# A change to a kernel

A Trainium2 kernel in raw Bass. Each change is traced through the code before it is run; then its result is given, and at the end why.

## The inputs

The reference program's inputs, by name, type and shape:

~~~text
L0_attn_x: float32 [8, 1024, 256]
L0_attn_w_down_q: float32 [128, 256]
L0_attn_w_down_kv: float32 [128, 256]
L0_attn_w_up_q: float32 [1024, 128]
L0_attn_w_up_k: float32 [1024, 128]
L0_attn_w_up_v: float32 [1024, 128]
L0_attn_w_out: float32 [256, 1024]
L0_attn_ln_scale: float32 [256]
L0_attn_ln_bias: float32 [256]
L0_ffn_gate_W: float32 [256, 8]
L0_ffn_W1: float32 [8, 256, 128]
L0_ffn_b1: float32 [8, 128]
L0_ffn_W2: float32 [8, 128, 256]
L0_ffn_b2: float32 [8, 256]
L0_ffn_Ws1: float32 [256, 128]
L0_ffn_bs1: float32 [128]
L0_ffn_Ws2: float32 [128, 256]
L0_ffn_bs2: float32 [256]
L0_ffn_route_scale: float32 []
~~~

## The kernel

This version passes the check below. Parts that the changes do not touch are left out, as marked.

~~~python
import concourse.bass as bass
from concourse import mybir
from contextlib import ExitStack
class Once:
    def __init__(self, eng):
        self.eng, self.seen = eng, {}
    def wait_ge(self, sem, value):
        if self.seen.get(sem.name, 0) < value:
            self.eng.wait_ge(sem, value)
            self.seen[sem.name] = value
class Signal:
    def __init__(self, sem, by=1, begun=0):
        self.sem, self.by, self.at, self.n = sem, by, {}, begun
    def expect(self, keys):
        for key in keys:
            self.n += self.by
            self.at[key if isinstance(key, tuple) else (key,)] = self.n
        return self
    def __call__(self, *key):
        return self.sem, self.at[key]
    def past(self, *key):
        return self.sem, self.at.get(key, 0)
class Banks:
    def __init__(self, n, uses):
        self.of = {use: i % n for i, use in enumerate(uses)}
        self.before = {use: uses[i - n] if i >= n else None for i, use in enumerate(uses)}
def macaron_kernel(nc, a, out):
    fp32, fp32r, bf16 = mybir.dt.float32, mybir.dt.float32r, mybir.dt.bfloat16
    ALU, ACT, AX = mybir.AluOpType, mybir.ActivationFunctionType, mybir.AxisListType
    NB, S, D = 8, 1024, 256
    T = S // 128
    E, H = 8, 128
    NE = E + 1
    G = 2 * E + 1
    GK = 32 + G
    GF0 = 64
    NP = 8
    GP = 2
    NPT = 6
    NAT = 4
    NH = 4
    NX = 3
    EPS = 1e-5
    SCALE = 0.125
    BIG = 3.0e38
    LAG = 3
    AHEAD = 3
    def rows(x, b):
        return x[b * S:(b + 1) * S, :].rearrange("(i p) d -> p i d", p=128)
    x1 = nc.dram_tensor("x1", [NB * S, D], fp32, kind="Internal").ap()
    x2 = nc.dram_tensor("x2", [NB * S, D], fp32, kind="Internal").ap()
    ctx = ExitStack()
    X0 = ctx.enter_context(nc.sbuf_tensor("X0", [128, T, D], fp32))
    Y0 = ctx.enter_context(nc.sbuf_tensor("Y0", [128, T, D], fp32))
    XS = ctx.enter_context(nc.sbuf_tensor("XS", [128, T, D], fp32))
    ident = ctx.enter_context(nc.sbuf_tensor("ident", [128, 128], fp32))
    lns = ctx.enter_context(nc.sbuf_tensor("lns", [128, 4], fp32))
    WD = [ctx.enter_context(nc.sbuf_tensor(x, [128, 2 * 128], fp32)) for x in ("WDq", "WDkv")]
    WU = [ctx.enter_context(nc.sbuf_tensor(x, [128, S], fp32)) for x in ("WQ", "WK")]
    gWp = ctx.enter_context(nc.sbuf_tensor("gWp", [128, 2, 128], fp32r))
    b2s = ctx.enter_context(nc.sbuf_tensor("b2s", [GK, D], fp32r))
    sel, desc = (ctx.enter_context(nc.sbuf_tensor(x, [n, E], fp32)) for x, n in (("sel", 2 * E), ("desc", 128)))
    rsc, b1 = (ctx.enter_context(nc.sbuf_tensor(x, [128, n], fp32)) for x, n in (("rsc", 1), ("b1", NE)))
    ahead = Signal(ctx.enter_context(nc.semaphore("ahead")), 16).expect(range(5))
    def once():
        return [("stats", i) for i in range(4)] + [("spread", 0), None, None] + [("norm", i) for i in range(4)]
    counts = {}
    def ffn(tag, src, dst, second, held):
        with ExitStack() as local:
            def sb(name, shape, dt):
                return local.enter_context(nc.sbuf_tensor(tag + name, shape, dt))
            def sig(name, by=1):
                before = counts.get(name)
                counts[name] = now = Signal(before.sem if before else ctx.enter_context(nc.semaphore("f" + name)), by,
                                            before.n if before else 0)
                return now
            W2h, W2l = sb("W2h", [128, NE * D], fp32r), sb("W2l", [128, NE * D], fp32r)
            W1h, W1l = sb("W1h", [128, NE, 2, H], fp32r), sb("W1l", [128, NE, 2, H], fp32r)
            gWf = sb("gWf", [128, 2 * E], fp32)
            LT = sb("LT", [2 * E, S], fp32)
            GB = [sb(f"GB{i}", [128, E, 512], fp32) for i in range(2)]
            W1f, W2f = (g[:, :, :].rearrange("p e n -> p (e n)")[:, 0:NE * 2 * H] for g in GB)
            b2f = sb("b2f", [GK, D], fp32)
            XB = [X0, XS, sb("XB2", [128, T, D], fp32)]
            XH = [sb(f"XH{i}", [128, 2, S], fp32r) for i in range(2)]
            XL = [sb(f"XL{i}", [128, 2, S], fp32r) for i in range(2)]
            ST, MV, RS = sb("ST", [128, T, 6], fp32), sb("MV", [128, T, 2], fp32), sb("RS", [128, T], fp32)
            HALF = sb("HALF", [128, T], fp32)
            EG, SC = sb("EG", [128, T * E], fp32), sb("SC", [128, T, E], fp32)
# ... lines 90 to 92 left out
            DN, WA, WB = sb("DN", [128, T], fp32), sb("WA", [128, T], fp32), sb("WB", [128, T], fp32)
            GF = sb("GF", [128, T, E], fp32)
            G2 = sb("G2", [128, T, GF0 + E], fp32r)
            GT = [sb(f"GT{i}", [GK, S], fp32r) for i in range(2)]
            GR = [sb(f"GR{i}", [GF0 + E, S], fp32) for i in range(2)]
            GD = [nc.dram_tensor(f"{tag}GD{i}", [E, S], fp32, kind="Internal").ap() for i in range(2)]
            HB = [sb(f"HB{i}", [128, 512], fp32) for i in range(NH)]
            GF32 = [sb(f"GF32{i}", [128, 512], fp32) for i in range(NH)]
            GH = [sb(f"GH{i}", [128, 512], fp32r) for i in range(NH)]
            GL = [sb(f"GL{i}", [128, 512], fp32r) for i in range(NH)]
            PO = local.enter_context(nc.psum_tensor(tag + "PO", [128, 1024], fp32))
            PS = [local.enter_context(nc.psum_tensor(f"{tag}PS{i}", [128, 512], fp32)) for i in range(2)]
            PM = [local.enter_context(nc.psum_tensor(f"{tag}PM{i}", [128, 512], fp32)) for i in range(4)]
            units = [(b, t, e) for b in range(NB) for t in range(2) for e in range(NE)]
            N = len(units)
            last_unit = {b: 18 * b + 17 for b in range(NB)}
            def prepare(b):
                normed = [s and (s[0], b, 0, s[1]) for s in once()] if b or not second else []
                picks = [("pick", b, i) for i in range(8)]
                return (normed + [None] + [("turn", b, t, c) for t in range(2) for c in range(2)] + [None]
                        + [("logit", b, t) for t in range(2)] + [None, ("choose", b)] + picks
                        + [None] * 4 + [("gates", b)])
            def after():
                again = [s and (s[0], NB, r, s[1]) for r in range(2) for s in once()]
                return [None] * (2 * LAG + 2) + [("next", 0), None, None] + again if not second else []
            order, first = [], prepare(0)
# ... lines 119 to 121 left out
            for n in range(N + LAG):
                if n < N:
                    b, t, e = units[n]
                    if t == 0 and e == 0:
                        order += ready
                        ready = prepare(b + 1) if b + 1 < NB else after()
# ... lines 128 to 139 left out
            def named(*names):
                return [step for step in order if step[0] in names]
# ... lines 142 to 149 left out
            dve_w = sig("wd").expect(["w1"])
            stats = sig("stats").expect([s[1:3] for s in named("spread")])
            means = sig("means").expect([s[1:3] for s in named("spread")])
            scales = sig("scales", 2).expect([s[1:3] for s in named("spread")])
            normed = sig("normed").expect([s[1:3] for s in named("norm") if s[3] == 3])
            turned, high, low = (sig(x).expect([s[1:] for s in named("turn")]) for x in ("turned", "high", "low"))
            logits, logit_out = sig("logits").expect(halves), sig("logito").expect(halves)
            lined, sigm, picked = sig("lined").expect(batches), sig("sigm").expect(batches), sig("picked", 26).expect(batches)
            gate_t, gate_out = sig("gatet").expect(halves), sig("gateo", 2).expect(halves)
            landed = [sig(f"gd{t}", 16).expect(batches) for t in range(2)]
            spread = [[sig(f"gb{t}{e}", 16).expect(batches) for e in range(E)] for t in range(2)]
            upped, acted = sig("up").expect(range(N)), sig("acted").expect(range(N))
            gated = sig("gated").expect([n for n in range(N) if units[n][2] < E])
# ... lines 163 to 166 left out
            def gate_ready(n):
                return gated(n) if units[n][2] < E else acted(n)
# ... lines 169 to 172 left out
            def freed(use):
                if use[0] == "turn":
                    return low(*use[1:])
                if use[0] == "up":
                    return acted(use[1])
                if use[0] == "logit":
                    return logit_out(*use[1:])
                if use[0] == "choose":
                    return sigm(use[1])
                return gate_out(use[1], use[2])
            def tensor(pe):
                def take(ring, use):
                    if ring.before[use]:
                        pe.wait_ge(*freed(ring.before[use]))
                    return ring.of[use]
                for step in order:
# ... lines 189 to 239 left out
                    elif name == "down":
# ... lines 241 to 245 left out
                        for i in range(4):
                            o, tok = PO[:, i * D:(i + 1) * D], slice(i * 128, (i + 1) * 128)
                            if n and e == 0 and i % 2 == 0:
                                before = units[n - 1]
                                pe.wait_ge(*added(before[0], before[1], i // 2))
                            pe.eng.matmul(o, GH[n % NH][:, tok], W2h[:, cols], start=e == 0 and i % 2 == 0, stop=False,
                                          skip_group_check=True)
                            pe.eng.matmul(o, GH[n % NH][:, tok], W2l[:, cols], start=False, stop=False, skip_group_check=True)
# ... lines 254 to 319 left out
            def vector(dve):
                def then(ins):
                    ins.then_inc(picked.sem)
                    then.done += 1
                    dve.wait_ge(picked.sem, then.done)
                then.done = picked(0)[1] - 26
                def wide_of(x):
                    return x[:, :].unsqueeze(2).broadcast_to([128, T, E])
                descending = desc[:, :].unsqueeze(1).broadcast_to([128, T, E])
                for step in order:
# ... lines 330 to 335 left out
                    elif name in ("stats", "spread", "norm"):
                        _, b, r, i = step
                        X = Y0 if r else X0 if b == NB else XB[b % NX]
                        if name == "stats":
                            if b == NB:
                                dve.wait_ge(*(normed(NB, 0) if r else fetched(0)))
# ... lines 342 to 345 left out
                            if i == 3:
                                ins.then_inc(stats.sem)
                        elif name == "spread":
                            dve.wait_ge(*stats(b, r))
                            for k in range(T):
                                ins = dve.eng.bn_aggr(MV[:, k, :], ST[:, k, :])
# ... lines 352 to 414 left out
                    elif name == "gate":
                        n = step[1]
                        b, t, e = units[n]
                        if e < E:
                            dve.wait_ge(*acted(n))
                            dve.wait_ge(*spread[t][e](b))
                            dve.wait_ge(*low_h.past(n - NH))
                            dve.eng.tensor_tensor(GF32[n % NH][:, :], HB[n % NH][:, :], GB[t][:, e, :],
# ... lines 423 to 433 left out
            def gpsimd(pool):
# ... lines 435 to 447 left out
                for step in order:
                    name = step[0]
                    if name == "spread":
                        _, b, r, _ = step
                        pool.wait_ge(*means(b, r))
                        pool.eng.tensor_scalar(RS[:, :], MV[:, :, 1], EPS, None, ALU.add).then_inc(scales.sem)
                        pool.wait_ge(scales.sem, scales(b, r)[1] - 1)
                        pool.eng.tensor_tensor(RS[:, :], RS[:, :], HALF[:, :], ALU.pow).then_inc(scales.sem)
                    elif name == "w2":
                        pool.wait_ge(*act_w("w2"))
                        pool.wait_ge(*seconds("w2"))
                        if not second:
                            pool.eng.tensor_tensor(b2s[32:GK, :], b2f[32:GK, :], b2s[32:GK, :], ALU.subtract).then_inc(pool_w.sem)
                            pool.wait_ge(*pool_w("b2"))
                        pool.eng.tensor_tensor(W2l[:, :], W2f, W2h[:, :], ALU.subtract).then_inc(pool_w.sem)
                        pool.wait_ge(*pool_w("w2"))
                    elif name == "split":
                        n = step[1]
                        pool.wait_ge(*high_h(n))
                        pool.wait_ge(*downed.past(n - NH))
                        pool.eng.tensor_tensor(GL[n % NH][:, :], GF32[n % NH][:, :], GH[n % NH][:, :],
                                               ALU.subtract).then_inc(low_h.sem)
            def sync(sp):
                def load(b):
                    sp.wait_ge(*stored[b % NX].past(b - NX))
                    sp.eng.dma_start(XB[b % NX][:, :, :], rows(src, b)).then_inc(loaded[b % NX].sem, 16)
                if not second:
                    load(0)
                    for x, name in ((ident, "ident"), (gWf, "gate"), (sel, "sel"), (rsc, "rs"), (desc, "desc"), (b1, "b1")):
                        sp.eng.dma_start(x[:, :], a[name]).then_inc(small.sem, 16)
                sp.eng.dma_start(W1f, a["W1"]).then_inc(firsts.sem, 16)
                if not second:
                    sp.eng.dma_start(b2f[:, :], a["b2"]).then_inc(seconds.sem, 16)
                sp.eng.dma_start(W2f, a["W2"]).then_inc(seconds.sem, 16)
                for sem, count in held:
                    sp.wait_ge(sem, count)
                for b in range(1, NX):
                    load(b)
                for step in order:
                    name = step[0]
                    if name == "gates":
                        _, b = step
                        for t in range(2):
                            sl = slice(t * 512, (t + 1) * 512)
                            if b == 0:
                                sp.wait_ge(*(pool_w("w2") if t else dve_w("w1")))
                            sp.wait_ge(gate_out.sem, gate_out(b, t)[1] - 1)
                            for e in range(E):
                                sp.wait_ge(*spread[t][e].past(b - 2))
                            sp.eng.dma_start(GD[b % 2][:, sl], GR[b % 2][GF0:GF0 + E, sl]).then_inc(landed[t].sem, 16)
                        for t in range(2):
                            sl = slice(t * 512, (t + 1) * 512)
                            sp.wait_ge(*landed[t](b))
                            for e in range(E):
                                if b:
                                    sp.wait_ge(*gated(18 * (b - 1) + 9 * t + e))
                                line = GD[b % 2][e:e + 1, sl].broadcast_to([128, 512])
                                sp.eng.dma_start(GB[t][:, e, :], line).then_inc(spread[t][e].sem, 16)
                    elif name == "down":
                        b, t, e = units[step[1]]
                        if t == 1 and e == NE - 1:
                            sp.wait_ge(*added(b, 1, 1))
                            sp.eng.dma_start(rows(dst, b), XB[b % NX][:, :, :]).then_inc(stored[b % NX].sem, 16)
                            if b + NX < NB:
                                load(b + NX)
                    elif name == "next":
                        for x, source in ((lns, "ln"), (WD[0], "wdq"), (WD[1], "wdkv"), (WU[0], "wq"), (WU[1], "wk")):
                            sp.eng.dma_start(x[:, :], a[source]).then_inc(ahead.sem, 16)
                        sp.wait_ge(*stored[0](0))
                        sp.wait_ge(*stored[(NB - 2) % NX](NB - 2))
                        sp.eng.dma_start(X0[:, :, :], rows(dst, 0)).then_inc(fetched.sem, 16)
                for b in range(NB - NX, NB - 1 if not second else NB):
                    sp.wait_ge(*stored[b % NX](b))
            launch(tensor, scalar, vector, gpsimd, sync)
            return [stored[(NB - 1) % NX](NB - 1)]
    def launch(tensor, scalar, vector, gpsimd, sync):
        with nc.Block() as block:
            @block.tensor
            def _(eng):
                tensor(Once(eng))
            @block.scalar
            def _(eng):
                scalar(Once(eng))
            @block.vector
            def _(eng):
                vector(Once(eng))
            @block.gpsimd
            def _(eng):
                gpsimd(Once(eng))
            @block.sync
            def _(eng):
                sync(Once(eng))
    def attention(src, dst, held):
        with ExitStack() as local:
            def sb(name, shape, dt):
                return local.enter_context(nc.sbuf_tensor("at" + name, shape, dt))
            def sig(name, by=1):
                return Signal(ctx.enter_context(nc.semaphore("at" + name)), by)
            WV, WO = sb("WV", [128, S], fp32), sb("WO", [128, NP * D], fp32)
            COS, SIN = sb("COS", [128, S], fp32), sb("SIN", [128, S], fp32)
            ones = sb("ones", [128, 64], fp32)
            XB, Y = [X0, XS], Y0
            ST, MV, RS = sb("ST", [128, T, 6], fp32), sb("MV", [128, T, 2], fp32), sb("RS", [128, T], fp32)
            HALF, NG = sb("HALF", [128, T], fp32), sb("NG", [128, T], fp32)
            A, B = sb("A", [128, 2 * T], fp32), sb("B", [128, 2 * T], fp32)
            C = [[sb(f"CQ{i}", [128, S], fp32), sb(f"CKV{i}", [128, S], fp32)] for i in range(2)]
            HT = sb("HT", [128, 2, 512], fp32)
            U = sb("U", [128, 2, S], fp32)
            R = [sb(f"R{i}", [128, 512], fp32) for i in range(2)]
            VT = [sb(f"VT{i}", [128, 512], fp32) for i in range(2)]
            QH, QL, KH, KL = ([sb(f"{x}{i}", [128, S], fp32r) for i in range(2)] for x in ("QH", "QL", "KH", "KL"))
            SH = [sb(f"SH{t}", [128, 2, 512], fp32) for t in range(2)]
            V = [sb(f"V{i}", [128, T, 128], fp32) for i in range(2)]
            PT = [sb(f"PT{i}", [128, 2, 512], fp32) for i in range(NPT)]
            R, VT = R + [PT[1][:, h, :] for h in range(2)], VT + [PT[2][:, h, :] for h in range(2)]
            ACC = [sb(f"ACC{i}", [128, 2, 512], fp32) for i in range(3)]
            RSUM, RQ = [sb(f"RSUM{i}", [128, S], fp32) for i in range(2)], sb("RQ", [128, 2, 16], fp32)
            RI = sb("RI", [128, 16], fp32)
            RD = [nc.dram_tensor(f"atRD{i}", [2, S], fp32, kind="Internal").ap() for i in range(2)]
            AT = sb("AT", [128, NAT, S], fp32)
            NM = sb("NM", [128, 2, 2, 4, 2], fp32)
            MC, ML = sb("MC", [128, 2, 2, 4], fp32), [sb(f"ML{t}", [8, 128], fp32) for t in range(2)]
            MD = [nc.dram_tensor(f"atMD{i}", [2, 2 * 512], fp32, kind="Internal").ap() for i in range(2)]
            PO = local.enter_context(nc.psum_tensor("atPO", [128, 512], fp32))
            PS = [local.enter_context(nc.psum_tensor(f"atPS{i}", [128, 2, 512], fp32)) for i in range(3)]
            OT = local.enter_context(nc.psum_tensor("atOT", [128, 512], fp32))
            HI = [slice(0, 64), slice(64, 128)]
            NN = NB * NP
            PER = 8
            begin, early, late, end = ((0, 0), {}), ((0, 1), {}), ((1, 0), {}), ((1, 1), {})
            def at(table, m, period, *steps):
                (tick, _), steps_of = table
                steps_of.setdefault(2 * (PER * (m - 1) + period) + tick, []).extend(steps)
            TURNS = [(-21, late), (-20, late), (-17, early), (-17, late), (-9, early), (-9, late), (-8, early), (-8, late)]
            for m in range(NN):
                b, p = divmod(m, NP)
                if p == 0:
                    names = ("turn", "latent")
                    uses = [(name, b, t, i) for t in range(2) for name in names for i in range(2)]
                    if b == 0:
                        uses = [(name, b, t, i) for name in names for t in range(2) for i in range(2)]
                    for (period, table), use in zip(TURNS, uses):
                        at(table if b else early, m, period if b else -7, use)
                    if b:
                        for i in range(4):
                            at(end, m, -40 + i, ("stats", b, i))
                        for k in range(T):
                            at(end, m, -33 + k, ("norm", b, k))
                        at(end, m, -36, ("spread", b))
                for k, (i, t) in enumerate(((0, 0), (1, 0), (1, 1), (0, 1))):
                    at(early, m, k - 6, ("raise", m, i, t))
                    at(end, m, k - 5, ("rotate", m, i, t))
                at(end, m, -1, ("high", m, 1))
                at(early, m, 0, ("high", m, 0))
                at(end, m, 0, ("klow", m))
                at(early, m, 1, ("value", m, 0))
                at(end, m, 1, ("qlow", m))
                at(early, m, 6, ("value", m, 1))
                for t in range(2):
                    at(begin, m, 5 + 4 * t, ("minus", m, t))
                    at(late, m, 5 + 4 * t, ("row", m, t))
                    at(early, m, 6 + 4 * t, ("shift", m, t))
                    at(late, m, 14 + 4 * t, ("sum", m, t))
                if m < NN - 1:
                    at(end, m, 19, ("invert", m))
                    at(end, m, 20, ("inverse", m))
                    at(end, m, 21, ("broadcast", m))
                    at(begin, m, 23, ("divide", m, 0), ("divide", m, 1))
                if p % GP == GP - 1:
                    for u, (period, table) in enumerate([(24, early), (24, late), (27, late), (28, late)]):
                        at(table, m, period, ("outward", m, u))
                if p == NP - 1:
                    for u, period in enumerate((25, 26, 28, 30)):
                        at(end, m, period, ("store", b, u))
                        if b + 2 < NB:
                            at(end, m, period + 3 - u // 2, ("load", b + 2, u))
            at(end, NN - 4, 0, ("next", 0))
            for i in range(4):
                at(end, NN - 4, 3 + i, ("stats", NB, i))
            for k in range(T):
                at(end, NN - 4, 10 + k, ("norm", NB, k))
            at(end, NN - 4, 7, ("spread", NB))
            def tile(name, x):
                n, r = divmod(x, 2 * T)
                return [(name, n, r // T, r % T)] if 0 <= n < NN else []
            def most_of(x):
                n, r = divmod(x + 14, 2 * T)
                return [("most", n, r // 2, r % 2)] if 0 <= n < NN else []
            def others_of(x):
                return [step for (tick, _), table in (begin, early, late, end) if tick == x % 2 for step in table.pop(x, [])]
            order = []
            for x in range(-42, 2 * PER * (NN + 4), 3):
                order += tile("score", x) + most_of(x) + tile("fill", x + 2) + tile("score", x + 1)
                order += others_of(x) + tile("attend", x - 1)
                order += [step for step in tile("gather", x - 1) if step[3] % 4 and step[1:3] + (step[3] // 4,) != (NN - 1, 1, 1)]
                order += most_of(x + 1) + tile("score", x + 2) + most_of(x + 2)
                if x % T == T - 1:
                    order += tile("fill", x + 3) + tile("attend", x) + others_of(x + 1) + tile("fill", x + 4) + tile("attend", x + 1)
                else:
                    order += tile("fill", x + 3) + others_of(x + 1) + tile("fill", x + 4) + tile("attend", x) + tile("attend", x + 1)
                order += [step for i in range(2) for step in tile("gather", x + i)
                          if step[3] % 4 and step[1:3] + (step[3] // 4,) != (NN - 1, 1, 1)] + others_of(x + 2)
            assert not any(table for _, table in (begin, early, late, end))
            def events(*names):
                return [step[1:] for step in order if step[0] in names]
            def filler(n, t, j):
                x = (2 * n + t) * T + j
                return 2 if x % 3 == 2 else x % 2
            SEQ = {(0, 0): 0, (1, 0): 1, (1, 1): 2, (0, 1): 3}
            def swap_of(n, i, t):
                at_ = SEQ[i, t]
                before = [x for x, y in SEQ.items() if y == (at_ - 2) % 4][0]
                if n == 0:
                    return at_, None
                if n == 1 and at_ < 2:
                    return at_, (0, *[x for x, y in SEQ.items() if y == at_][0])
                return at_ % 2, (n, *before) if at_ >= 2 else (n - 1, *before)
            heads, halves = [(n,) for n in range(NN)], [(n, t) for n in range(NN) for t in range(2)]
            ups, outs = sig("w1", 16).expect(range(2)), sig("w2", 16).expect(range(2))
            loaded = [sig(f"ld{u}", 16).expect(range(1, NB)) for u in range(4)]
            stored = [sig(f"st{u}", 16).expect(range(NB)) for u in range(4)]
            made = sig("made").expect(range(2))
            stats, means = (sig(x).expect(events("spread")) for x in ("stats", "means"))
            scales = sig("scales").expect([(b, k) for b, in events("spread") for k in range(11 if b < NB else 4)])
            normed = sig("normed").expect(events("spread"))
            fetched = sig("fetched", 16).expect(range(1))
            turned, hidden = (sig(x).expect(events("turn")) for x in ("turned", "hidden"))
            latent, latent_out = (sig(x).expect(events("latent")) for x in ("latent", "latento"))
            raised, raw, cosine = (sig(x).expect(events("raise")) for x in ("raised", "raw", "cosine"))
            swapped = [sig(f"swap{k}", 32).expect([s for s in events("raise") if swap_of(*s)[0] == k]) for k in range(4)]
            rotated = sig("rotated").expect(events("rotate"))
            high = sig("high").expect(events("high"))
            qlow, klow = (sig(x).expect(events(x)) for x in ("qlow", "klow"))
            valued, value_out = (sig(x).expect(events("value")) for x in ("valued", "valueo"))
            most, most_out = (sig(x).expect(events("most")) for x in ("most", "mosto"))
            minus = sig("minus").expect(halves)
            row, row_out = sig("row").expect(halves), sig("rowo").expect(halves)
            written = sig("written", 16).expect(halves)
            shift = [sig(f"shift{t}", 16).expect(heads) for t in range(2)]
            filled = [sig(f"filled{i}").expect([s for s in events("fill") if filler(*s) == i]) for i in range(3)]
            score, grown = (sig(x).expect(events("score")) for x in ("score", "grown"))
            attended, attend_out = sig("attended").expect(events("attend")), sig("attendo").expect(halves)
            gathered = sig("gathered").expect(events("gather"))
            summed, sum_out = sig("sum").expect(halves), sig("sumo").expect(halves)
            columns, inverse, lines = sig("columns", 64).expect(heads), sig("inverse", 2).expect(heads), sig("lines", 32).expect(heads)
            broadcast = sig("broadcast", 32).expect(heads)
            ended = sig("ended").expect([(t, x) for t in range(2) for x in ("inverse", "divided")])
            divided = sig("divided").expect(halves)
            outward, added = (sig(x).expect(events("outward")) for x in ("outward", "added"))
            def group(n):
                return n - n % GP + GP - 1
            def acc(n, t, half):
                return (2 * (2 * n + t) + half) % 3
            def summed_before(n, t, half):
                use = 2 * (2 * n + t) + half - 3
                return summed.past(use // 4, use // 2 % 2)
            def earlier(n, t, j, by):
                k = (2 * n + t) * T + j - by
                return (k // T // 2, k // T % 2, k % T) if k >= 0 else None
            others = [s for s in order if s[0] in ("turn", "latent", "raise", "value", "row", "sum", "outward")]
            first = others[:12]
            assert [s[0] for s in first] == ["turn"] * 4 + ["latent"] * 4 + ["raise"] * 4
            room = {use: PS[i // 2 % 3][:, i % 2, :] for i, use in enumerate(first)}
            other_before = dict(zip(first[6:], first))
            other_before.update(zip(others[13:-4], others[12:]))
            room.update({use: PS[i // 2][:, i % 2, :] for i, use in enumerate(others[-4:])})
            assert others[-4:] == [("outward", NN - 1, u) for u in range(4)]
            def place(use):
                return room.get(use, OT[:, :])
            def buffer(b, t):
                return PT[0] if (b, t) == (0, 1) else HT
            FREED = {"turn": hidden, "latent": latent_out, "raise": cosine, "value": value_out,
                     "row": row_out, "outward": added,
                     "sum": lambda n, t: sum_out(n, t) if n < NN - 1 else ended(t, "inverse")}
            ring = Banks(3, [s for s in order if s[0] in ("score", "most")])
            def tensor(pe):
                def free(use):
                    before = other_before.get(use)
                    if before:
                        pe.wait_ge(*FREED[before[0]](*before[1:]))
                def take(use):
                    before = ring.before[use]
                    if before:
                        pe.wait_ge(*(grown if before[0] == "score" else most_out)(*before[1:]))
                    else:
                        for i in (2 * ring.of[use] + 6, 2 * ring.of[use] + 7):
                            pe.wait_ge(*FREED[first[i][0]](*first[i][1:]))
                    return PS[ring.of[use]]
                for step in order:
                    name = step[0]
                    if name == "turn":
                        _, b, t, c = step
                        free(step)
                        if b:
                            pe.wait_ge(*normed(b))
                        pe.wait_ge(*ahead(4))
                        o = place(step)
                        for i in range(4):
                            ins = pe.eng.transpose(o[:, i * 128:(i + 1) * 128],
                                                   Y[:, 4 * t + i, c * 128:(c + 1) * 128], ident[:, :])
                        ins.then_inc(turned.sem)
                    elif name == "latent":
                        _, b, t, i = step
                        free(step)
                        pe.wait_ge(*hidden(b, t, 1))
                        for c in range(2):
                            ins = pe.eng.matmul(place(step), WD[i][:, c * 128:(c + 1) * 128], buffer(b, t)[:, c, :],
                                                start=c == 0, stop=c == 1)
                        ins.then_inc(latent.sem)
                    elif name == "raise":
                        _, n, i, t = step
                        b, p = divmod(n, NP)
                        free(step)
                        pe.wait_ge(*latent_out(b, 1, 1))
                        pe.wait_ge(*ahead(4))
                        for c in range(2):
                            ins = pe.eng.matmul(place(step)[HI[c], :], WU[i][:, p * 128 + 64 * c:p * 128 + 64 * c + 64],
                                                C[b % 2][i][:, t * 512:(t + 1) * 512], start=True, stop=True)
                        ins.then_inc(raised.sem)
                    elif name == "value":
                        _, n, t = step
                        b, p = divmod(n, NP)
                        free(step)
                        pe.wait_ge(*latent_out(b, 1, 1))
                        pe.wait_ge(*outs(1))
                        for i in range(4):
                            for c in range(2):
                                tok = (4 * t + i) * 128 + 64 * c
                                ins = pe.eng.matmul(OT[HI[c], i * 128:(i + 1) * 128], C[b % 2][1][:, tok:tok + 64],
                                                    WV[:, p * 128:(p + 1) * 128], start=True, stop=True)
                        ins.then_inc(valued.sem)
                    elif name == "most":
                        _, n, q, t = step
                        bank = take(step)
                        pe.wait_ge(*high(n, 1))
                        pe.wait_ge(*high(n, 0))
                        for h in range(2):
                            ins = pe.eng.matmul(bank[:, h, :], QH[n % 2][HI[h], q * 128:(q + 1) * 128],
                                                KH[n % 2][HI[h], t * 512:(t + 1) * 512], start=True, stop=True)
                        ins.then_inc(most.sem)
                    elif name == "row":
                        _, n, t = step
# ... lines 790 to 793 left out
                    elif name == "score":
# ... lines 795 to 802 left out
                        pairs = ((KL[n % 2], QH[n % 2]), (KH[n % 2], QL[n % 2]), (KH[n % 2], QH[n % 2]))
                        for k, (kk, q) in enumerate(pairs):
                            for h in range(2):
                                ins = pe.eng.matmul(bank[:, h, :], kk[HI[h], keys], q[HI[h], sl], start=False, stop=k == 2,
                                                    skip_group_check=True)
                        ins.then_inc(score.sem)
                    elif name == "attend":
                        _, n, t, j = step
                        pe.wait_ge(*value_out(n, j // 4))
                        if j == 0 and (n or t):
                            pe.wait_ge(*(attend_out(n, 0) if t else attend_out(n - 1, 1)))
                        pe.wait_ge(*grown(n, t, j))
# ... lines 815 to 819 left out
                    elif name == "sum":
                        _, n, t = step
                        free(step)
                        pe.wait_ge(*made(1))
                        if n == NN - 1:
                            pe.wait_ge(*gathered(n, t, 3 if t else T - 1))
                            parts = [ACC[acc(n, t, half)] for half in range(2 - t)]
                            if t:
                                pe.wait_ge(*grown(n, t, T - 1))
                                parts += [PT[((2 * n + t) * T + j) % NPT] for j in range(4, T)]
                            for x, part in enumerate(parts):
                                for h in range(2):
                                    ins = pe.eng.matmul(OT[HI[h], :], ones[:, :], part[:, h, :], start=x == 0, stop=x == len(parts) - 1)
# ... lines 833 to 841 left out
                    elif name == "outward":
                        _, n, u = step
                        p = n % NP
                        free(step)
                        if n < NN - 1:
                            pe.wait_ge(*divided(n, u // 2))
                        else:
# ... lines 849 to 860 left out
            def scalar(act):
                for step in order:
                    name = step[0]
                    if name == "norm":
                        _, b, k = step
                        X = X0 if b == NB else XB[b % 2]
# ... lines 867 to 894 left out
                    elif name == "row":
# ... lines 896 to 898 left out
                        act.eng.activation(ML[t][:, :], OT[0:8, 0:128], ACT.Copy).then_inc(row_out.sem)
                    elif name == "fill" and filler(*step[1:]) < 2:
                        _, n, t, j = step
                        before = ring.before[("score", n, t, j)]
# ... lines 903 to 905 left out
                    elif name == "score":
# ... lines 907 to 913 left out
                        act.eng.activation(PT[k % NPT][:, :, :], PS[ring.of[step]][:, :, :], ACT.Exp, scale=SCALE).then_inc(grown.sem)
                    elif name == "attend":
                        _, n, t, j = step
                        if j == T - 1:
# ... lines 918 to 920 left out
                            act.eng.activation(AT[:, n % NAT, t * 512:(t + 1) * 512], PO[:, :], ACT.Copy).then_inc(attend_out.sem)
                    elif name == "sum" and step[1] < NN - 1:
                        _, n, t = step
                        act.wait_ge(*summed(n, t))
                        act.wait_ge(*divided.past(n - 2, t))
                        act.eng.activation(RSUM[n % 2][:, t * 512:(t + 1) * 512], OT[:, :], ACT.Copy).then_inc(sum_out.sem)
            def vector(dve):
                for step in order:
                    name = step[0]
                    if name == "stats":
                        _, b, i = step
                        X = X0 if b == NB else XB[b % 2]
# ... lines 933 to 935 left out
                        if i == 3:
                            ins.then_inc(stats.sem)
                    elif name == "spread":
                        _, b = step
                        dve.wait_ge(*stats(b))
                        dve.wait_ge(*scales.past(b - 1, 10))
                        for k in range(T):
# ... lines 943 to 967 left out
                    elif name == "most":
# ... lines 969 to 971 left out
                        dve.eng.tensor_reduce(NM[:, q // 4, :, q % 4, t], PS[ring.of[step]][:, :, :], AX.X, ALU.max, negate=True).then_inc(most_out.sem)
                    elif name == "fill" and filler(*step[1:]) == 2:
                        _, n, t, j = step
                        before = ring.before[("score", n, t, j)]
# ... lines 976 to 978 left out
                    elif name == "minus":
# ... lines 980 to 982 left out
                        dve.eng.tensor_reduce(MC[:, t, :, :], NM[:, t, :, :, :], AX.X, ALU.min, negate=False).then_inc(minus.sem)
                    elif name == "sum" and step[1] == NN - 1:
                        _, n, t = step
                        sums, o = (x[:, t * 512:(t + 1) * 512] for x in (RSUM[n % 2], AT[:, n % NAT, :]))
# ... lines 987 to 1010 left out
            def gpsimd(pool):
# ... lines 1012 to 1014 left out
                for step in order:
                    name = step[0]
                    if name == "spread":
                        _, b = step
                        one, two = slice(0, T), slice(T, 2 * T)
                        mean, var = MV[:, :, 0], MV[:, :, 1]
                        def then(k, ins):
                            ins.then_inc(scales.sem)
                            pool.wait_ge(*scales(b, k))
# ... lines 1024 to 1053 left out
                    elif name == "klow":
# ... lines 1055 to 1057 left out
                        pool.eng.tensor_tensor(KL[n % 2][:, :], U[:, 1, :], KH[n % 2][:, :], ALU.subtract).then_inc(klow.sem)
                    elif name == "gather":
                        _, n, t, j = step
                        k = (2 * n + t) * T + j
# ... lines 1062 to 1068 left out
            def sync(sp):
                def load(b, u):
                    some = slice(2 * u, 2 * u + 2)
                    sp.wait_ge(*stored[u].past(b - 2))
                    sp.eng.dma_start(XB[b % 2][:, some, :], rows(src, b)[:, some, :]).then_inc(loaded[u].sem, 16)
                for x, name in ((COS, "cos"), (SIN, "sin")):
                    sp.eng.dma_start(x[:, :], a[name]).then_inc(ups.sem, 16)
                for x, name in ((WV, "wv"), (WO, "wo")):
                    sp.eng.dma_start(x[:, :], a[name]).then_inc(outs.sem, 16)
                for sem, count in held:
                    sp.wait_ge(sem, count)
                for u in range(4):
                    load(1, u)
                for step in order:
                    name = step[0]
# ... lines 1084 to 1124 left out
                    elif name == "store":
# ... lines 1126 to 1128 left out
                        sp.eng.dma_start(rows(dst, b)[:, some, :], XB[b % 2][:, some, :]).then_inc(stored[u].sem, 16)
                    elif name == "load":
                        _, b, u = step
                        load(b, u)
                    elif name == "next":
                        for u in range(4):
# ... lines 1135 to 1137 left out
            return [stored[u](NB - 1) for u in range(4)]
    held = ffn("f1", a["x"], x1, False, [])
    held = attention(x1, x2, held)
    ffn("f2", x2, out, True, held)
def _tables(np):
    inv = 1.0 / 10000.0 ** (np.arange(0, 64, 2, dtype=np.float32) / 64)
    freqs = np.outer(np.arange(1024, dtype=np.float32), inv)
    cos = np.concatenate([np.cos(freqs), np.cos(freqs)], -1)[:, ::2]
    sin = np.concatenate([np.sin(freqs), np.sin(freqs)], -1)[:, ::2]
    dim = np.arange(128) % 64 // 2
    sign = np.where(np.arange(128) % 2 == 0, -1.0, 1.0).astype(np.float32)
    return cos[:, dim].T.astype(np.float32), (sin[:, dim].T * sign[:, None]).astype(np.float32)
def kernel(**inputs):
# ... lines 1151 to 1159 left out
    def chunks(w):
        return w.reshape(-1, 128, w.shape[1]).transpose(1, 0, 2).reshape(128, -1)
# ... lines 1162 to 1188 left out
    for name, x in arrays.items():
        x = np.ascontiguousarray(x)
        maps["in_" + name] = x
        args[name] = nc.dram_tensor("in_" + name, x.shape, _mybir.dt.from_np(x.dtype), kind="ExternalInput").ap()
    out = nc.dram_tensor("out_0", (8192, 256), _mybir.dt.float32, kind="ExternalOutput").ap()
# ... lines 1194 to 1197 left out
~~~

## The check

Each version is built for the chip and then run in the instruction-level simulator with its race detector on. The run must end, and the outputs must be finite and agree with the reference within bounds. A version can fail by a data race, a semaphore race, a deadlock, NaN or inf, wrong values, a read of memory that it has not written, or a refusal by the build. The simulator fills memory that was never written with NaN and refuses most reads of bytes that still belong to an earlier tile.

## Change 1, to the kernel above

~~~diff
--- before.py
+++ after.py
@@ -614,13 +614,13 @@
                     at(end, m, 21, ("broadcast", m))
                     at(begin, m, 23, ("divide", m, 0), ("divide", m, 1))
                 if p % GP == GP - 1:
-                    for u, (period, table) in enumerate([(24, early), (24, late), (27, late), (28, late)]):
+                    for u, (period, table) in enumerate([(24, late), (31, early), (31, late), (32, early)]):
                         at(table, m, period, ("outward", m, u))
                 if p == NP - 1:
-                    for u, period in enumerate((25, 26, 28, 30)):
+                    for u, period in enumerate((27, 31, 32, 32)):
                         at(end, m, period, ("store", b, u))
                         if b + 2 < NB:
-                            at(end, m, period + 3 - u // 2, ("load", b + 2, u))
+                            at(end, m, period + 4, ("load", b + 2, u))
             at(end, NN - 4, 0, ("next", 0))
             for i in range(4):
                 at(end, NN - 4, 3 + i, ("stats", NB, i))
@@ -633,20 +633,20 @@
             def most_of(x):
                 n, r = divmod(x + 14, 2 * T)
                 return [("most", n, r // 2, r % 2)] if 0 <= n < NN else []
+            def gathers(attends):
+                return [("gather",) + s[1:] for s in attends if s[3] % 4 and s[1:3] + (s[3] // 4,) != (NN - 1, 1, 1)]
             def others_of(x):
                 return [step for (tick, _), table in (begin, early, late, end) if tick == x % 2 for step in table.pop(x, [])]
-            order = []
+            order, held = [], []
             for x in range(-42, 2 * PER * (NN + 4), 3):
                 order += tile("score", x) + most_of(x) + tile("fill", x + 2) + tile("score", x + 1)
-                order += others_of(x) + tile("attend", x - 1)
-                order += [step for step in tile("gather", x - 1) if step[3] % 4 and step[1:3] + (step[3] // 4,) != (NN - 1, 1, 1)]
+                order += others_of(x) + held + tile("attend", x - 1)
+                order += gathers(held + tile("attend", x - 1))
                 order += most_of(x + 1) + tile("score", x + 2) + most_of(x + 2)
-                if x % T == T - 1:
-                    order += tile("fill", x + 3) + tile("attend", x) + others_of(x + 1) + tile("fill", x + 4) + tile("attend", x + 1)
-                else:
-                    order += tile("fill", x + 3) + others_of(x + 1) + tile("fill", x + 4) + tile("attend", x) + tile("attend", x + 1)
-                order += [step for i in range(2) for step in tile("gather", x + i)
-                          if step[3] % 4 and step[1:3] + (step[3] // 4,) != (NN - 1, 1, 1)] + others_of(x + 2)
+                now, held = tile("attend", x), tile("attend", x + 1)
+                if x % T < T - 1:
+                    now, held = now + held, []
+                order += tile("fill", x + 3) + others_of(x + 1) + tile("fill", x + 4) + now + gathers(now) + others_of(x + 2)
             assert not any(table for _, table in (begin, early, late, end))
             def events(*names):
                 return [step[1:] for step in order if step[0] in names]
~~~

### Trace

1. The diff, hunk by hunk.
 - Hunk 1a: `outward` moves to (24, late), (31, early), (31, late), (32, early). It touches the OT bank, AT and `added`.
 - Hunk 1b: `store` periods become 27, 31, 32, 32, and `load` comes at period + 4. These touch XB (X0, XS), `stored[u]` and `loaded[u]`.
 - Hunk 2a: a helper `gathers(attends)` appears.
 - Hunk 2b: `order = []` becomes `order, held = [], []`.
 - Hunk 2c: the `x % T == T - 1` branch goes. The second attend may be carried in `held` into the next trip.

2. Attend and gather order. Each trip emits `held + tile("attend", x - 1)`, then `now`. At x = 15 (15 % 8 = 7), `now` is attend 15 and `held` is attend 16. The next trip, x = 18, emits attend 16, then attend 17. At x = 18, 18 % 8 = 2, so `now` is attend 18 and 19 and `held` is []. No tile is lost or doubled, and tiles stay ascending. The gathers keep the same filter and follow their attends. PT has NPT = 6 slots. Holding tile x+1 delays its attend past score x+3 and x+4, and the oldest live tile there is x+1, with the newest x+4. Four tiles fit in six slots, so the ring itself does not force a cycle.

3. Outward against AT. The key for period P is 16(m-1) + 2P + tick. Outward u=0 sits at 16m+33, u=1 at 16m+46, u=2 at 16m+47 and u=3 at 16m+48. AT slot (m-1) % 4 is next written by head m+3: its t=0 half after attend 16m+55, its t=1 half after 16m+63. Outward u=0,1 use t=0 (`divided(n, u // 2)`) and u=2,3 use t=1. All come before the rewrites in the list. The act lines 918 to 920 that would carry the wait are left out. The list order at least permits it.

4. The assert `others[-4:] == [("outward", NN - 1, u) ...]`. For m = 63, sums lie at period 14 and 18, and the four outwards are the last of the listed kinds. The assert holds.

5. Store after outward. u=1: outward 46, store 47. u=2: outward 47, store 49. u=3: outward 48, store 49. u=0: outward 33, store 39. Each store follows its outward.

6. Loads against stats, with m = 8b+7. Batch b+2 begins at head m+9, so `("stats", b+2, i)` at period -40+i sits at 16(m+8) - 80 + 2i + 1 = 16m+49+2i, that is 49, 51, 53, 55. The new loads sit at period 31, 35, 36, 36, that is 47, 55, 57, 57. Before the change they sat at 41, 43, 45, 49, each ahead of its stats. Does sync have to pass something that vector must feed before load u=1 at 55? For m = 7, stats i=1 is at 163 and load u=1 at 167. Raise of head 12, k=1, is at 166. On PE, score 167 takes the ring place of most 165, whose `most_out` comes from vector, after stats at 163. That score precedes raise 166 in the list. If stats i waits on `loaded[i]`, and sync's raise step waits for `raw`, the three queues close a cycle. Lines 933 to 935 (vector) and 1084 to 1124 (sync) are left out, so this stays a likely hang that begins at batch 2 of attention.

7. The name `held`. The signature is `def attention(src, dst, held)`, and the caller passes `held = ffn("f1", a["x"], x1, False, [])`, which is `[stored[(NB - 1) % NX](NB - 1)]`, that is the completion count of the store of batch 7. Inside attention, `order, held = [], []` rebinds that parameter. Nothing between the signature and that line consumes it.

8. Who reads it? `sync(sp)` is a closure in attention with `for sem, count in held: sp.wait_ge(sem, count)`. It runs after the order is built, so it sees the last value. The range runs from -42 to below 1088 by 3, and its last x is 1086. 1086 % 8 = 6, below 7, so `held` ends as []. The loop does not raise an unpacking error. It waits on nothing.

9. What did that wait guard? ffn's sync issues `sp.eng.dma_start(rows(dst, b), XB[b % NX]...)` for b = 7. XB there is `[X0, XS, XB2]` and 7 % 3 = 1, so the DMA reads XS. ffn's tail waits `range(NB - NX, NB - 1)`, batches 5 and 6 only. Then attention's sync issues COS, SIN, WV, WO and `load(1, u)` for four u. There `XB, Y = [X0, XS], Y0`, so load 1 writes XS[:, 2u:2u+2, :].

10. Does another line order them? `sp.wait_ge(*stored[u].past(b - 2))` with b = 1 asks past(-1), count 0, and `Once` drops a wait of 0. Attention's `stored` are new semaphores. The issue is on the same SP queue, but the Trainium skill's DMA page says a later DMA is not ordered after an earlier one by engine or queue, and that the completion semaphore is the ordering an author has. That page also says a completed later descriptor implies the earlier one on that ring has finished reading. That covers reads on one SDMA engine only. The store covers [128, 8, 256] and the load [128, 2, 256], and nothing in the code makes the order explicit.

11. Could the block end cover it? The Block closes over engine streams, while the DMA completes by its own semaphore. The explicit tail waits for 5 and 6, plus a returned pair for 7, show that the completion is carried by hand. No printed line besides the lost one waits for batch 7.

12. The DRAM side of the same loss: `rows(src, 7)` of x1 is written by that store and read by attention's `load(7, u)`. Its waits are on attention's `stored[u]` of batch 5, not on ffn's store 7. So a read after write in x1 also has no semaphore. Hence even if the XS pair were accepted as queue-ordered, this pair needs data landed in DRAM, which queue order does not give.

13. The second ffn: attention still returns `[stored[u](NB - 1) for u in range(4)]`, and ffn's own `held` is untouched. That boundary is sound.

14. Weighing. The lost wait follows from printed lines alone, holds on every schedule, and is met at the opening of attention, before the batch 2 stats where step 6 suspects a cycle. The forecast is a data race on XS between ffn's last store and attention's first loads, with the hang of step 6 as the runner-up.

Verdict before the run: it fails with a data race (chance of passing: 3 in 100).

### Result

The version deadlocked.

~~~text
DeadlockException: Deadlock detected!
simulate(): machine quiescent with 8 timeline(s) still parked — deadlock:
  Core 0: DVE waits for SP, SP waits for DVE.
  Core 0: DVE is stuck at I-31215 (BNStats, kernel.py:935): atld1 (Sem158) is 16 and must be >= 32. SP I-40146 (DMACopy, kernel.py:1073) would add 16, but comes 6 instructions after I-40138, where SP is stuck; 5 more instructions would add to it.
  Core 0: SP is stuck at I-40138 (EventSemaphore, just before kernel.py:1091): atraw (Sem176) is 48 and must be >= 49. DVE I-31219 (TensorTensor, kernel.py:953) would add 1, but comes 3 instructions after I-31215, where DVE is stuck; 207 more instructions would add to it.
  Core 0: PL is stuck at I-36635 (TensorTensor, kernel.py:1068): atsum (Sem204) is 19 and must be >= 20. PE I-9458 (Matmult, kernel.py:839) would add 1, but comes 4 instructions after I-9454, where PE is stuck; 108 more instructions would add to it.
  Core 0: PE is stuck at I-9454 (EventSemaphore, just before kernel.py:839): atcosine (Sem177) is 48 and must be >= 49. DVE I-31221 (TensorTensor, kernel.py:956) would add 1, but comes 4 instructions after I-31215, where DVE is stuck; 207 more instructions would add to it.
  Core 0: ACT is stuck at I-24887 (EventSemaphore, just before kernel.py:926): atsum (Sem204) is 19 and must be >= 20. PE I-9458 (Matmult, kernel.py:839) would add 1, but comes 4 instructions after I-9454, where PE is stuck; 108 more instructions would add to it.
~~~

## Trying a fix

Step 6 found this cycle: DVE is stuck in BNStats on `atld1` (16, needs 32), SP on `atraw` (48, needs 49), before its load. Each load must precede its `stats`; `31 + u` gives that and stays after its store. Steps 7 to 12 name the second fault, the rebound `held`.

~~~diff
--- before.py
+++ after.py
@@ -621,5 +621,5 @@
                         at(end, m, period, ("store", b, u))
                         if b + 2 < NB:
-                            at(end, m, period + 4, ("load", b + 2, u))
+                            at(end, m, 31 + u, ("load", b + 2, u))
             at(end, NN - 4, 0, ("next", 0))
             for i in range(4):
@@ -638,13 +638,13 @@
             def others_of(x):
                 return [step for (tick, _), table in (begin, early, late, end) if tick == x % 2 for step in table.pop(x, [])]
-            order, held = [], []
+            order, carried = [], []
             for x in range(-42, 2 * PER * (NN + 4), 3):
                 order += tile("score", x) + most_of(x) + tile("fill", x + 2) + tile("score", x + 1)
-                order += others_of(x) + held + tile("attend", x - 1)
-                order += gathers(held + tile("attend", x - 1))
+                order += others_of(x) + carried + tile("attend", x - 1)
+                order += gathers(carried + tile("attend", x - 1))
                 order += most_of(x + 1) + tile("score", x + 2) + most_of(x + 2)
-                now, held = tile("attend", x), tile("attend", x + 1)
+                now, carried = tile("attend", x), tile("attend", x + 1)
                 if x % T < T - 1:
-                    now, held = now + held, []
+                    now, carried = now + carried, []
                 order += tile("fill", x + 3) + others_of(x + 1) + tile("fill", x + 4) + now + gathers(now) + others_of(x + 2)
             assert not any(table for _, table in (begin, early, late, end))
~~~

Loads fall at 16m+47, 49, 51, 53, ahead of `stats` at 49, 51, 53, 55, and stores at 39, 47, 49, 49 precede them. SP then issues each load before the `raise` steps from 16m+52 that need `raw` from behind its `stats`. The parameter `held` again carries the count of ffn's batch 7 store. Semaphore totals stay the same. The remaining risk is a left-out wait that the later `outward` steps or the carried attends disturb, hidden so far by the deadlock. Chance of passing: 87 in 100.

The patched version passed the check.

The pass confirms that loads listed before their stats remove the cycle; it was not run on a chip. "Each load must precede its `stats`" is too strong: it need only precede SP's first wait, directly or through another queue, on vector's work behind those stats. The try also says that SP issues each load before the `raise` steps from 16m+52, but load 3, at 16m+53, follows the raise at 16m+52. That is harmless, since vector lists stats 3, its reader, only at 16m+55, behind its work for that raise. "Second fault" is unproven: no run tested the rename alone. The patch cures the deadlock, giving up as much as six ticks of the loads' delay (loads 1 and 2 move from 16m+55 and 16m+57 to 16m+49 and 16m+51).

## Why change 1 failed

The rule comes from the code and the message: each engine walks `order` in sequence, so a load listed late can wait behind a step that vector must feed.

Before the change, batch 2's loads fell at keys 153, 155, 157 and 161, ahead of their stats at 161, 163, 165 and 167. A chip would hang too: these are unsatisfiable waits on in-order streams, which the hang page of the Trainium skill names as a cause.

The trace in hindsight. Step 14 went wrong. It ranked "a data race on XS" first and left step 6's hang as "the runner-up". Step 6 had the deciding numbers, 163 against 167, but closed the cycle through a PE score and the raise at 166. The nearer pair is raise k=0 at 164, between stats 163 and load 167, and it needs only DVE and SP. The printed `swapped`, counted over raises by 32 per use, suggested DMAs fed by `raw`; the wait itself lies in left-out lines.

Steps 7 to 9 are right that `order, held = [], []` empties the parameter. Yet the failing run passed the opening of attention with the rebinding in place and reported a deadlock, not a race. Step 14 assumed that a missing printed wait must be reported.

For XS, the load's write comes after the store's read within one ring; across engines nothing orders them. Both DMAs cover 128 partitions, so each partition's bytes likely use one ring. For x1 batch 7, step 12 is right that queue order alone does not land the data. It leaves out that the completion increment of a later DMA lands only after every earlier write from that engine, by the skill's DMA page. `load(7, u)` waits on such later DMAs, the stores of batch 5, so this pair is likely ordered as well. The patched version restores the explicit wait, and no run shows harm without it.

To carry over. When loads move later in a step list that all queues share, compute each load's key against its first reader and look for any step between them where the loading queue waits on that reader's engine, directly or through another queue. A cycle found by such key arithmetic outranks a race whose reporting by the checker is uncertain.
